# A change to a kernel

A Trainium2 kernel in raw Bass. Each change is traced through the code before it is run; then its result is given, and at the end why.

## The inputs

From the reference program:

~~~python
kernel_name = 'mk_gnn_resnorm_d4_gnn_r64_4f5d85'
~~~

The reference program's inputs, by name, type and shape:

~~~text
x: float32 [100000, 32]
src: int32 [50000]
dst: int32 [50000]
edge_attr_2: float32 [50000, 2]
edge_attr_32: float32 [50000, 32]
node_vec1: float32 [100000, 1]
node_vec1_n2: float32 [100000, 1]
L0_gnn_weight: float32 [25, 32, 32]
L0_gnn_root_weight: float32 [32, 32]
L0_gnn_att_weight: float32 [64]
L0_gnn_bias: float32 [32]
L1_gnn_eps: float32 [5]
L1_gnn_W1: float32 [5, 32, 32]
L1_gnn_b1: float32 [5, 32]
L1_gnn_W2: float32 [5, 32, 32]
L1_gnn_b2: float32 [5, 32]
~~~

## The kernel

This version passes the check below. Parts that the changes do not touch are left out, as marked.

~~~python
from contextlib import ExitStack
import concourse.bass as bass
from concourse import mybir
F32 = mybir.dt.float32
I32 = mybir.dt.int32
ALU = mybir.AluOpType
ACT = mybir.ActivationFunctionType
AX_X = mybir.AxisListType.X
P = 128
G = 4
ROW = G * P
NEG_BIG = -2.0 ** 126
# ... lines 13 to 15 left out
def ds(start, size):
    return bass.ds(start, size)
def wait(eng, sem, value):
    if not (isinstance(value, int) and value <= 0):
        eng.wait_ge(sem, value)
class Chain:
    def __init__(self, eng, sem, per, first=0):
        self.eng, self.sem, self.per, self.first = eng, sem, per, first
        self.base, self.n = first, 0
    def body(self, number):
        self.base, self.n = self.first + number * self.per, 0
# ... lines 27 to 29 left out
    def wait(self, n=None):
        self.eng.wait_ge(self.sem, self.base + (self.n if n is None else n))
def gnn_program(nc, x, src, dst, edge_attr_2, edge_attr_32, node_vec1, node_vec1_n2,
                spline_w, root_w, att_w, bias, gine_eps, gine_w1, gine_b1, gine_w2, gine_b2, out):
    N, D = x.shape
    E = src.shape[0]
    K = 5
    LAST = gine_eps.shape[0] - 1
    assert P % D == 0 and spline_w.shape[0] == K * K
    B = P // D
    COLS = -(-N // P)
    NT = COLS * P
    LASTP = N - (P - 1) * COLS
    HEAD = 112
    STEP = 3 * B
    CH = 4 * STEP
    CHUNKS = COLS // CH
    TAIL = COLS - CHUNKS * CH
    assert CHUNKS % 2 == 0 and 0 < TAIL < CH
    HALF = CHUNKS // 2
    STEPS = [list(range(0, CH, STEP)), list(range(0, TAIL, STEP))]
    NSTEP = CHUNKS * len(STEPS[0]) + len(STEPS[1])
    SLOT_USES = (HALF + 1, HALF)
    MAIN = E // P
    REST = E - MAIN * P
    TILES = -(-(MAIN + 1) // (2 * G)) * 2 * G
# ... lines 56 to 60 left out
    AW = D + 1
# ... lines 62 to 66 left out
    with ExitStack() as ctx:
        def sb(name, shape, dt=F32):
            return ctx.enter_context(nc.sbuf_tensor(name, shape, dt))
        def sem(name):
            return ctx.enter_context(nc.semaphore(name))
        def pair(name):
            return [sem(name + "_0"), sem(name + "_1")]
        xs = sb("xs", [P, COLS, D])
# ... lines 75 to 82 left out
        hat = [sb("hat0", [P, TILES, K]), sb("hat1", [P, TILES, K])]
        ident = sb("ident", [P, P])
# ... lines 85 to 87 left out
        root = sb("root", [P, P + B])
# ... lines 89 to 93 left out
        w1 = sb("w1", [P, P])
        w2 = sb("w2", [P, P])
        b1 = sb("b1", [P, 1])
        b2 = sb("b2", [P, 1])
# ... lines 98 to 106 stand in the diff
        first_at = [sb(f"first_at{k}", [P, G], I32) for k in range(2)]
        key_at = [sb(f"key_at{k}", [P, G]) for k in range(2)]
        st = [sb(f"st{k}", [P, G, SW]) for k in range(2)]
        st_new = [sb(f"st_new{k}", [P, G, SW]) for k in range(2)]
        msg = [sb(f"msg{k}", [P, G, D]) for k in range(2)]
        val = [sb(f"val{k}", [P, G, AW]) for k in range(2)]
        tmax = [sb(f"tmax{k}", [P, 2, G]) for k in range(2)]
        expo = [sb(f"expo{k}", [P, 2, G]) for k in range(2)]
# ... lines 115 to 121 stand in the diff
            if start is not None:
                at[0] = start
            n = 1
            for s in shape:
                n *= s
            v = arena[:, at[0]:at[0] + n]
            at[0] += n
            assert at[0] <= ARENA
            if len(shape) == 2:
                v = v.rearrange("p (a b) -> p a b", a=shape[0])
            if len(shape) == 3:
                v = v.rearrange("p (a b c) -> p a b c", a=shape[0], b=shape[1])
            return v
# ... lines 135 to 137 left out
        z = cut([G, K, D])
        ty = cut([G, K, D])
        zt_a = cut([ROW])
        zt_b = cut([ROW])
        lw = cut([G, D])
        ZERO = 1048
# ... lines 144 to 158 stand in the diff
        zeroed = sem("zeroed")
        x_in = pair("x_in")
        turned, turned_sb, mixed, unmixed = sem("turned"), sem("turned_sb"), sem("mixed"), sem("unmixed")
        rooted = sem("rooted")
        init_stored = pair("init_stored")
        e0 = sem("e0_steps")
        rows_at, keys_at, dst_rows_at = sem("rows_at"), sem("keys_at"), sem("dst_rows_at")
        x_got, st_got = pair("x_got"), pair("st_got")
        z_ready, z_turned, z_turned_sb, y_ready = sem("z_ready"), sem("z_turned"), sem("z_turned_sb"), sem("y_ready")
        y_used, t_ready, t_row, max_ready = sem("y_used"), sem("t_ready"), sem("t_row"), sem("max_ready")
        key_row, apart_ready, same_ready = sem("key_row"), sem("apart_ready"), sem("same_ready")
        expo_in, expo_out, val_ready, sum_ready, st_ready = (sem("expo_in"), sem("expo_out"), sem("val_ready"),
                                                             sem("sum_ready"), sem("st_ready"))
        first_ready = sem("first_ready")
        st_sent = pair("st_sent")
        ge = [None] + [sem(f"e{l}_steps") for l in (1, 2, 3)]
        g_rows_at, g_keys_at, g_firsts_at = sem("g_rows_at"), sem("g_keys_at"), sem("g_firsts_at")
        g_got, attr_in = pair("g_got"), pair("attr_in")
        g_key_row, g_same, g_sent_in, g_relu, g_sum, g_sum_sb = (sem("g_key_row"), sem("g_same"), sem("g_sent_in"),
                                                                 sem("g_relu"), sem("g_sum"), sem("g_sum_sb"))
        agg_sent = pair("agg_sent")
        n_steps = [sem(f"n{l}_steps") for l in range(4)]
        n_in = pair("n_in")
        n_expo_in, n_expo_out, n_share, n_scaled = sem("n_expo_in"), sem("n_expo_out"), sem("n_share"), sem("n_scaled")
        n_y, n_centred, n_squared, n_rstd, n_done = (sem("n_y"), sem("n_centred"), sem("n_squared"), sem("n_rstd"),
                                                     sem("n_done"))
        n_var, n_std = sem("n_var"), sem("n_std")
        n_weighted = sem("n_weighted")
        m_h, m_turned, m_turned_sb, m_hid, m_hid_sb, m_out, m_out_sb, m_back, m_back_used = (
            sem("m_h"), sem("m_turned"), sem("m_turned_sb"), sem("m_hid"), sem("m_hid_sb"), sem("m_out"),
            sem("m_out_sb"), sem("m_back"), sem("m_back_used"))
# ... lines 190 to 201 left out
        def sizes(n, c):
            w = min(STEP, n - c) * D
            assert w % P == 0 or w < P
            return min(P, w), -(-w // P) * P
        def cols(i, s):
            return (2 * i + s) * CH
        def chunks(eng, body):
            body(0, 0, CH)
            body(0, 1, CH)
            with eng.Fori(1, HALF - 1) as i:
                body(i, 0, CH)
                body(i, 1, CH)
# ... lines 214 to 219 stand in the diff
            with eng.Fori(1, NG // 2 - 1) as i:
                body(i, 0)
                body(i, 1)
            body(NG // 2 - 1, 0)
            body(NG // 2 - 1, 1)
# ... lines 225 to 240 left out
        def loaded(l, i, s):
            if l == 0:
                return 32 * (i + 1)
            return 32 * SLOT_USES[s] + 16 * ((l - 1) * SLOT_USES[s] + i + 1)
# ... lines 245 to 251 left out
        def in_layer(l, i, s):
            return l * (CHUNKS + 1) + 2 * i + s
# ... lines 254 to 259 left out
        def _(sp):
# ... lines 261 to 277 left out
            for i in range(K):
                to = w_a[i * D:(i + 1) * D, :, :] if i < B else w_b[:, :, :]
# ... lines 280 to 284 left out
            def load_x(i, s, n):
# ... lines 286 to 289 left out
                to = y[s].rearrange("p c w -> p (c w)")
# ... lines 291 to 293 left out
                if have:
                    sp.dma_start(to[P - 1:P, 0:have * D], x_last[:, ds(c, have * D)]).then_inc(x_in[s], 16)
            def store_init(i, s, n):
                sp.wait_ge(rooted, 2 * i + s + 1)
                c = cols(i, s) * SW
                for t in range(2):
                    sp.dma_start(table(state[t], SW)[:, ds(c, n * SW)],
                                 node_in[s][0][:, 0:n, :].rearrange("p c w -> p (c w)")).then_inc(init_stored[s], 16)
                    if n == TAIL:
                        sp.dma_start(state[t][NT:RT, :].rearrange("(p c) w -> p (c w)", p=P),
                                     node_in[s][0][:, 0:G, :].rearrange("p c w -> p (c w)")).then_inc(init_stored[s], 16)
# ... lines 305 to 309 left out
            with sp.Fori(1, HALF - 1) as i:
                load_and_store(i, 0, CH)
                load_and_store(i, 1, CH)
            load_and_store(HALF - 1, 0, CH)
            load_and_store(HALF - 1, 1, CH)
# ... lines 315 to 323 stand in the diff
                piece = max(n for n in range(1, ZERO + 1) if per % n == 0)
                sp.dma_start(t.rearrange("(p c) w -> p (c w)", p=P).rearrange("p (a b) -> p a b", b=piece),
                             zeros[:, 0:piece].unsqueeze(1).to_broadcast([P, per // piece, piece])).then_inc(zeroed, 16)
            def load_attr(i, k):
                wait(sp, g_relu, 2 * i + k - 1)
                if isinstance(i, int) and (2 * i + k + 1) * G > MAIN:
                    left = MAIN - (2 * i + k) * G
                    sp.dma_start(attr[k][:, 0:left, :], edge_attr_32[0:MAIN * P, :].rearrange(
                        "(p t) w -> p t w", p=P)[:, MAIN - left:MAIN, :]).then_inc(attr_in[k], 16)
                    sp.dma_start(attr[k][0:REST, left, :], edge_attr_32[MAIN * P:E, :]).then_inc(attr_in[k], 16)
                    return
                sp.dma_start(attr[k][:, :, :].rearrange("p t w -> p (t w)"),
                             edge_attr_32[0:MAIN * P, :].rearrange("(p t) w -> p (t w)", p=P)[
# ... lines 337 to 343 stand in the diff
                            sp.dma_start(node_in[s][t][:, 0:n, :].rearrange("p c w -> p (c w)"),
                                         table(state[t], SW)[:, ds(c, n * SW)]).then_inc(n_in[s], 16)
                    else:
                        w = AW if l == 1 else D
                        sp.dma_start(node_in[s][0].rearrange("p c w -> p (c w)")[:, 0:n * w],
                                     table(agg[l], w)[:, ds(cols(i, s) * w, n * w)]).then_inc(n_in[s], 16)
                return body
            def store_nodes(l, i, s, n):
                c = cols(i, s) * D
                if l == 2:
                    sp.wait_ge(n_weighted, 2 * i + s + 1)
                    sp.dma_start(table(xt[3], D)[:, ds(c, n * D)],
                                 node_in[s][1].rearrange("p c w -> p (c w)")[:, 0:n * D]).then_inc(x_stored[s], 16)
                    return
                sp.wait_ge(n_done, in_layer(l, i, s) + 1)
                if l < 3:
                    sp.dma_start(table(xt[l + 1], D)[:, ds(c, n * D)], xs_flat[:, ds(c, n * D)]).then_inc(x_stored[s], 16)
                else:
                    sp.dma_start(out_head[:, ds(c, n * D)], xs_flat[0:HEAD, ds(c, n * D)]).then_inc(out_stored[s], 16)
                    sp.dma_start(out_mid[:, ds(c, n * D)], xs_flat[HEAD:P - 1, ds(c, n * D)]).then_inc(out_stored[s], 16)
            def nodes(l):
# ... lines 365 to 367 left out
                with sp.Fori(1, HALF) as i:
                    for s in range(2):
                        load(i, s, CH)
                        store_nodes(l, i - 1, s, CH)
                load(HALF, 0, TAIL)
                store_nodes(l, HALF - 1, 0, CH)
                store_nodes(l, HALF - 1, 1, CH)
# ... lines 375 to 380 stand in the diff
                nodes(l)
            sp.dma_start(out_last, xs_flat[P - 1:P, 0:LASTP * D]).then_inc(last_stored, 16)
            for s in range(2):
# ... lines 384 to 386 left out
        def _(pool):
# ... lines 388 to 422 left out
                pool.wait_ge(dst_rows_at, k + 1)
                gather_x(k)
            after_initial(pool)
# ... lines 426 to 457 stand in the diff
                    pool.wait_ge(g_rows_at, (l - 1) * NG + 2 * i + k + 1)
                    gather(xg[k], xt[l], src_at[k], g_got[k])
                def body(i, k):
                    g = (l - 1) * NG + 2 * i + k
                    pool.wait_ge(g_sum_sb, g + 1)
                    pool.wait_ge(g_firsts_at, g + 1)
                    wait(pool, agg_sent[1 - k], 16 * G * ((l - 1) * (NG // 2) + i + k))
                    scatter(agg[l], first_at[k], sums[k][:, :, 0:AW if l == 1 else D], agg_sent[k], compute_op=ALU.add)
                    if not is_last(i, k, 2):
                        get(i + 1, k)
# ... lines 468 to 471 left out
                get(0, 1)
                groups(pool, body)
            for l in (1, 2, 3):
# ... lines 475 to 492 stand in the diff
            def stage_keys(i, k, key, done):
                copy(key_at[k][:, :], key[:, ds((2 * i + k) * G, G)]).then_inc(done, 1)
            def stage_src(i, k, done):
                copy(src_at[k][:, :], src_row[:, ds((2 * i + k) * G, G)]).then_inc(done, 1)
# ... lines 497 to 501 left out
            def ahead0(i, k):
# ... lines 503 to 506 left out
                copy(zt_b[0:D, :], psum[0:D, 3, :]).then_inc(z_turned_sb, 1)
            def same0(i, k):
# ... lines 509 to 511 left out
                for a in range(G):
                    last = nc.scalar.activation(same[k][:, a, 0:(a + 1) * P], apart[:, a, 0:(a + 1) * P],
                                                ACT.Identity, bias=one[:, 0:1], scale=-1.0 / NEG_BIG)
                last.then_inc(same_ready, 1)
# ... lines 516 to 530 left out
                    same0(i + k, 1 - k)
            after_initial(act)
            ahead0(0, 0)
# ... lines 534 to 569 stand in the diff
                def prepare(i, k):
                    stage_src(i, k, g_rows_at)
                    stage_keys(i, k, dst_key, g_keys_at)
                def body(i, k):
                    g = (l - 1) * NG + 2 * i + k
                    act.wait_ge(g_got[k], 16 * G * ((l - 1) * (NG // 2) + i + 1))
                    if not is_last(i, k, 2):
                        act.wait_ge(g_key_row, g + 1)
                        act.wait_ge(g_same, g + 1)
                        prepare(i + 1, k)
                    if l == 1:
                        act.wait_ge(g_sent_in, g + 1)
                        wait(act, g_sum, g - 1)
                        nc.scalar.activation(val[k][:, :, 0:D], xg[k][:, :, :], ACT.Relu).then_inc(g_relu, 1)
                    wait(act, agg_sent[k], 16 * G * ((l - 1) * (NG // 2) + i))
                    if l > 1:
                        copy(first_at[k][:, :], dst_first[:, ds((2 * i + k) * G, G)]).then_inc(g_firsts_at, 1)
                    act.wait_ge(g_sum, g + 1)
                    w = AW if l == 1 else D
                    copy(sums[k][:, :, 0:w], bank(6 + k, G * w).rearrange("p (t w) -> p t w", w=w)).then_inc(g_sum_sb, 1)
# ... lines 590 to 595 left out
                after_edges(act, l)
                nodes(l)
        @block.tensor
# ... lines 599 to 622 stand in the diff
                                               ident[:, :])
                return last
            def turn0(i, k):
# ... lines 626 to 631 left out
                for t in range(G):
                    nc.tensor.transpose(psum[:, 2, t * P:(t + 1) * P],
                                        z[:, t, 0:B, :].rearrange("p k d -> p (k d)"), ident[:, :])
                    last = nc.tensor.transpose(psum[0:D, 3, t * P:(t + 1) * P], z[:, t, B, :], ident[:, :])
                last.then_inc(z_turned, 1)
            def spline0(i, k):
# ... lines 638 to 640 left out
                for t in range(G):
# ... lines 642 to 644 left out
                    last = nc.tensor.matmul(o, zt_b[0:D, t * P:(t + 1) * P],
# ... lines 646 to 652 left out
            def sum_shared(k, v, w, done):
                for a in range(G):
                    for b in range(a, G):
                        last = nc.tensor.matmul(psum[:, 6 + k, a * w:(a + 1) * w], same[k][:, b, a * P:(a + 1) * P],
# ... lines 657 to 675 left out
            def edges(l):
# ... lines 677 to 681 left out
                def body(i, k):
                    g = (l - 1) * NG + 2 * i + k
                    if not is_last(i, k, 1):
                        prepare(i + k, 1 - k)
                    pe.wait_ge(g_same, g + 1)
                    if l == 1:
                        pe.wait_ge(g_relu, g + 1)
                    else:
                        pe.wait_ge(g_got[k], 16 * G * ((l - 1) * (NG // 2) + i + 1))
                    wait(pe, g_sum_sb, g - 1)
                    sum_shared(k, val[k] if l == 1 else xg[k], AW if l == 1 else D, g_sum)
# ... lines 693 to 729 stand in the diff
            begin = Chain(dve, setup_steps, 0)
            def link(ins):
                begin.step(ins)
                begin.wait()
            v.memset(src_row[:, MAIN:TILES], -1)
# ... lines 735 to 742 stand in the diff
            for row, key in ((src_row, src_key), (dst_row, dst_key)):
                v.tensor_copy(key[:, :], row[:, :])
# ... lines 745 to 757 left out
            dve.wait_ge(consts_in, 16 * (5 * B + K + 4))
# ... lines 759 to 761 left out
            link(v.tensor_tensor(root[:, 0:P], root[:, 0:P], ident[:, :], ALU.add))
            link(v.tensor_scalar(eps1[:, :], eps1[:, :], 1.0, None, ALU.add))
            for s in range(2):
                link(v.memset(node_in[s][0], 0.0))
                link(v.memset(node_in[s][0][:, :, 1], NEG_BIG))
# ... lines 767 to 778 stand in the diff
                        bias_b[:, :].unsqueeze(1).unsqueeze(1).to_broadcast([P, nb, per, D]), ALU.add)
                    v.tensor_copy(node_in[s][0][:, c:c + w, 0].rearrange("p (b a) -> p b a", b=nb),
                                  o[:, :, P:P + per]).then_inc(unmixed, 1)
                dve.wait_ge(unmixed, step + 1)
# ... lines 783 to 802 left out
            def count_earlier(k):
                for a in range(G):
                    w = (a + 1) * P
                    at = a * (a + 1) // 2 * P
                    last = v.tensor_tensor_reduce(out=junk[:, at:at + w], in0=same[k][:, a, 0:w],
# ... lines 808 to 817 left out
            def apart0(i, k):
# ... lines 819 to 821 left out
                for a in range(G):
                    last = v.tensor_scalar(apart[:, a, :], bank(0), key_at[k][:, a:a + 1], NEG_BIG,
# ... lines 824 to 828 left out
            def message0(i, k):
# ... lines 830 to 832 left out
                for b in range(2):
                    last = v.tensor_tensor(
# ... lines 835 to 848 left out
            def max0(i, k):
                for a in range(G):
                    last = v.tensor_tensor_reduce(out=apart[:, a, :], in0=apart[:, a, :], in1=bank(1), scale=1.0,
# ... lines 852 to 854 left out
            def body0(i, k):
# ... lines 856 to 888 left out
                v.tensor_tensor(st_new[k][:, :, 2:SW], st_new[k][:, :, 2:SW],
                                bank(6 + k, G * AW).rearrange("p (t w) -> p t w", w=AW), ALU.add).then_inc(st_ready, 1)
# ... lines 891 to 902 left out
            max0(0, 0)
            c.first, c.per = c.n, E0_STEPS
# ... lines 905 to 922 stand in the diff
                        v.tensor_tensor(sm(0), a[:, :, 1], sm(2), ALU.subtract)
                        v.tensor_tensor(sm(1), b[:, :, 1], sm(2), ALU.subtract).then_inc(n_expo_in, 1)
                        dve.wait_ge(n_expo_out, 2 * i + s + 1)
                        v.tensor_tensor(sm(5), a[:, :, 2 + D], sm(0), ALU.mult)
                        c.step(v.tensor_tensor(sm(6), b[:, :, 2 + D], sm(1), ALU.mult))
# ... lines 928 to 932 left out
                        c.step(v.reciprocal(sm(2), sm(2)))
                        c.wait()
                        v.tensor_tensor(sm(3), sm(1), sm(2), ALU.mult).then_inc(n_share, 1)
                        c.step(v.tensor_tensor(sm(4), sm(0), sm(2), ALU.mult))
# ... lines 937 to 982 stand in the diff
                nonlocal c
                c = Chain(dve, ge[l], 2)
                def body(i, k):
                    c.body(2 * i + k)
                    g = (l - 1) * NG + 2 * i + k
                    dve.wait_ge(g_key_row, g + 1)
                    wait(dve, g_sum, g - 1)
                    for a in range(G):
                        w = (a + 1) * P
                        last = v.tensor_scalar(same[k][:, a, 0:w], bank(k)[:, 0:w], key_at[k][:, a:a + 1], None,
                                               ALU.is_equal)
                    last.then_inc(g_same, 1)
                    if l == 1:
                        dve.wait_ge(attr_in[k], attr_loaded(i, k))
                        dve.wait_ge(g_got[k], 16 * G * (i + 1))
                        v.tensor_tensor(xg[k][:, :, :], xg[k][:, :, :], attr[k][:, :, :], ALU.add).then_inc(g_sent_in, 1)
                        dve.wait_ge(g_same, g + 1)
                        count_earlier(k)
                        c.wait()
                        wait(dve, agg_sent[k], 16 * G * i)
                        cs = ds((2 * i + k) * G, G)
                        first_edges(k, dst_rel[:, cs], [first_at[k][:, :], dst_first[:, cs]], g_firsts_at)
# ... lines 1005 to 1036 left out
~~~

## The check

Each version is built for the chip and then run in the instruction-level simulator with its race detector on. The run must end, and the outputs must be finite and agree with the reference within bounds. A version can fail by a data race, a semaphore race, a deadlock, NaN or inf, wrong values, a read of memory that it has not written, or a refusal by the build. The simulator fills memory that was never written with NaN and refuses most reads of bytes that still belong to an earlier tile.

## Change 1, to the kernel above

~~~diff
--- before.py
+++ after.py
@@ -98,9 +98,9 @@
         eps1 = sb("eps1", [P, 1])
         one = sb("one", [P, 1])
         ln_eps = sb("ln_eps", [P, 1])
-        cj = sb("cj", [P, COLS])
-        ci = sb("ci", [P, COLS])
-        deg = hat[0][:, :, :].rearrange("p t k -> p (t k)")[:, 0:COLS]
+        cj = hat[0][:, :, :].rearrange("p t k -> p (t k)")[:, 0:COLS]
+        deg = hat[0][:, :, :].rearrange("p t k -> p (t k)")[:, COLS:2 * COLS]
+        ci = hat[1][:, :, :].rearrange("p t k -> p (t k)")[:, 0:COLS]
         xg = [sb(f"xg{k}", [P, G, D]) for k in range(2)]
         src_at = [sb(f"src_at{k}", [P, G], I32) for k in range(2)]
         dst_at = [sb(f"dst_at{k}", [P, G], I32) for k in range(2)]
@@ -115,7 +115,7 @@
         count = [sb(f"count{k}", [P, G]) for k in range(2)]
         attr = [sb(f"attr{k}", [P, G, D]) for k in range(2)]
         sums = [sb(f"sums{k}", [P, G, AW]) for k in range(2)]
-        ARENA = 13952
+        ARENA = 15168
         arena = sb("arena", [P, ARENA])
         at = [0]
         def cut(shape, start=None):
@@ -144,15 +144,14 @@
         zeros = cut([ZERO], ARENA - ZERO)
         node_in = [[cut([CH, SW], 0), cut([CH, SW])], [cut([CH, SW]), cut([CH, SW])]]
         y = [cut([CH, D]), cut([CH, D])]
-        sq = cut([CH, D])
-        xT = [cut([STEP * D]) for _ in range(2)]
-        hT = cut([STEP * D])
-        oT = cut([STEP * D])
+        sq = [cut([CH, D]), cut([CH, D])]
+        xT, hT, oT = ([cut([STEP * D]) for _ in range(2)] for _ in range(3))
         scratch = sb("scratch", [P, B, D])
         small = sb("small", [P, 2, 8, CH])
         psum = ctx.enter_context(nc.psum_tensor("psum", [P, 8, 512], F32))
         pool_consts = sem("pool_consts")
         cleared = sem("cleared")
+        factors_cleared = sem("factors_cleared")
         pool_turns, sp_turns = sem("pool_turns"), sem("sp_turns")
         edges_in, consts_in, nodes_in, last_stored = sem("edges_in"), sem("consts_in"), sem("nodes_in"), sem("last_stored")
         setup, setup_steps = sem("setup"), sem("setup_steps")
@@ -214,6 +213,30 @@
             body(HALF - 1, 0, CH)
             body(HALF - 1, 1, CH)
             body(HALF, 0, TAIL)
+        def before(i, s):
+            if isinstance(i, int) and 2 * i + s == 0:
+                return None
+            return (i, 0, CH) if s else (i - 1, 1, CH)
+        def behind(i, s):
+            if isinstance(i, int) and i == HALF:
+                return None
+            if not s:
+                return (i, 1, CH)
+            return (i + 1, 0, TAIL if isinstance(i, int) and i == HALF - 1 else CH)
+        def steps_at(i, s, n, lag):
+            per = len(STEPS[0])
+            for m in range(len(STEPS[n == TAIL])):
+                number = (2 * i + s) * per + m - lag
+                if isinstance(number, int) and number < 0:
+                    yield None
+                elif m >= lag:
+                    yield number, m % 2, STEPS[0][m], n
+                else:
+                    yield number, (m - lag) % 2, STEPS[0][m - lag], CH
+        def steps_left(lag):
+            for m in range(len(STEPS[1]) - lag, len(STEPS[1])):
+                number = CHUNKS * len(STEPS[0]) + m
+                yield (number, m % 2, STEPS[1][m], TAIL) if m >= 0 else (number, m % 2, STEPS[0][m], CH)
         def groups(eng, body):
             body(0, 0)
             body(0, 1)
@@ -315,9 +338,6 @@
             load_and_store(HALF, 0, TAIL)
             store_init(HALF - 1, 1, CH)
             store_init(HALF, 0, TAIL)
-            for v, to in ((node_vec1, cj), (node_vec1_n2, ci)):
-                sp.dma_start(to[0:P - 1, :], v[0:(P - 1) * COLS, :].rearrange("(p c) a -> p (c a)", p=P - 1)).then_inc(nodes_in, 16)
-                sp.dma_start(to[P - 1:P, 0:LASTP], v[(P - 1) * COLS:N, :].rearrange("(p c) a -> p (c a)", p=1)).then_inc(nodes_in, 16)
             sp.wait_ge(setup, 1)
             for t in agg[1:]:
                 per = RT // P * t.shape[1]
@@ -337,7 +357,7 @@
                                  :, ds((2 * i + k) * (G * D), G * D)]).then_inc(attr_in[k], 16)
             def load_nodes(l):
                 def body(i, s, n):
-                    wait(sp, n_done, in_layer(l, i, s) - 1)
+                    wait(sp, n_centred, in_layer(l, i, s) - 1)
                     if l == 0:
                         c = cols(i, s) * SW
                         for t in range(2):
@@ -375,6 +395,11 @@
                 store_nodes(l, HALF, 0, TAIL)
             after_states(sp)
             nodes(0)
+            sp.wait_ge(factors_cleared, 1)
+            for v, to in ((node_vec1, cj), (node_vec1_n2, ci)):
+                for a, b in ((0, HEAD), (HEAD, P - 1)):
+                    sp.dma_start(to[a:b, :], v[a * COLS:b * COLS, :].rearrange("(p c) a -> p (c a)", p=b - a)).then_inc(nodes_in, 16)
+                sp.dma_start(to[P - 1:P, 0:LASTP], v[(P - 1) * COLS:N, :].rearrange("(p c) a -> p (c a)", p=1)).then_inc(nodes_in, 16)
             groups(sp, load_attr)
             for l in (1, 2, 3):
                 after_edges(sp, l)
@@ -426,32 +451,42 @@
             groups(pool, body0)
             send_states(NG // 2 - 1, 1)
             def nodes(l):
-                def body(i, s, n):
-                    rst = small[:, s, 7, 0:n].unsqueeze(2).to_broadcast([P, n, D])
-                    xc = xs[:, ds(cols(i, s), n), :]
+                def flat(t, n):
+                    return t.rearrange("p c w -> p (c w)")[:, 0:n * D].rearrange("p (c w) -> p c w", w=D)
+                def factor(f, n):
+                    return f.unsqueeze(2).to_broadcast([P, n, D])
+                def scale(i, s, n):
                     if l == 0:
                         pool.wait_ge(n_share, 2 * i + s + 1)
-                        share = small[:, s, 3, 0:n].unsqueeze(2).to_broadcast([P, n, D])
-                        v = node_in[s][1][:, 0:n, 2:2 + D]
-                        nc.gpsimd.tensor_tensor(v, v, share, ALU.mult).then_inc(n_scaled, 1)
-                    if l >= 2:
+                        v, f = node_in[s][1][:, 0:n, 2:2 + D], small[:, s, 3, 0:n]
+                    else:
                         pool.wait_ge(n_in[s], loaded(l, i, s))
-                        if l == 2:
-                            pool.wait_ge(n_share, CHUNKS + 2)
-                        by = deg if l == 2 else ci
-                        v = node_in[s][0].rearrange("p c w -> p (c w)")[:, 0:n * D].rearrange("p (c w) -> p c w", w=D)
-                        nc.gpsimd.tensor_tensor(v, v, by[:, ds(cols(i, s), n)].unsqueeze(2).to_broadcast([P, n, D]),
-                                                ALU.mult).then_inc(n_scaled, 1)
+                        v, f = flat(node_in[s][0], n), (deg if l == 2 else ci)[:, ds(cols(i, s), n)]
+                    nc.gpsimd.tensor_tensor(v, v, factor(f, n), ALU.mult).then_inc(n_scaled, 1)
+                def finish(i, s, n):
+                    x_now = xs[:, ds(cols(i, s), n), :]
                     if l != 2:
                         pool.wait_ge(n_rstd, in_layer(l, i, s) + 1)
-                        nc.gpsimd.tensor_tensor(xc, y[s][:, 0:n, :], rst, ALU.mult).then_inc(n_done, 1)
+                        nc.gpsimd.tensor_tensor(x_now, y[s][:, 0:n, :], factor(small[:, s, 7, 0:n], n),
+                                                ALU.mult).then_inc(n_done, 1)
                     else:
                         pool.wait_ge(n_done, in_layer(l, i, s) + 1)
                         wait(pool, x_stored[s], 16 * (2 * SLOT_USES[s] + i))
-                        v = node_in[s][1].rearrange("p c w -> p (c w)")[:, 0:n * D].rearrange("p (c w) -> p c w", w=D)
-                        nc.gpsimd.tensor_tensor(v, xc, cj[:, ds(cols(i, s), n)].unsqueeze(2).to_broadcast([P, n, D]),
+                        nc.gpsimd.tensor_tensor(flat(node_in[s][1], n), x_now, factor(cj[:, ds(cols(i, s), n)], n),
                                                 ALU.mult).then_inc(n_weighted, 1)
+                def body(i, s, n):
+                    if l == 0:
+                        scale(i, s, n)
+                    if l >= 2 and behind(i, s):
+                        scale(*behind(i, s))
+                    if before(i, s):
+                        finish(*before(i, s))
+                if l == 2:
+                    pool.wait_ge(n_share, CHUNKS + 2)
+                if l >= 2:
+                    scale(0, 0, CH)
                 chunks(pool, body)
+                finish(HALF, 0, TAIL)
             nodes(0)
             def edges(l):
                 def get(i, k):
@@ -475,18 +510,17 @@
                 edges(l)
                 after_edges(pool, l)
                 if l == 2:
-                    pool.wait_ge(nodes_in, 16 * 4)
+                    pool.wait_ge(nodes_in, 16 * 6)
                 nodes(l)
         @block.scalar
         def _(act):
             copy = nc.scalar.copy
             def turned_x(i, s, n):
-                for m, c in enumerate(STEPS[n == TAIL]):
-                    step = (2 * i + s) * len(STEPS[0]) + m
+                for step, k, c, n in steps_at(i, s, n, 0):
                     rows, wide = sizes(n, c)
                     act.wait_ge(turned, step + 1)
                     wait(act, mixed, step - 1)
-                    copy(xT[m % 2][0:rows, 0:wide], psum[0:rows, m % 2, 0:wide]).then_inc(turned_sb, 1)
+                    copy(xT[k][0:rows, 0:wide], psum[0:rows, k, 0:wide]).then_inc(turned_sb, 1)
             act.wait_ge(setup, 1)
             def stage_dst(i, k):
                 copy(dst_at[k][:, :], dst_row[:, ds((2 * i + k) * G, G)]).then_inc(dst_rows_at, 1)
@@ -534,36 +568,64 @@
             same0(0, 0)
             groups(act, body0)
             def nodes(l):
+                def square(i, s, n):
+                    q = in_layer(l, i, s)
+                    act.wait_ge(n_centred, q + 1)
+                    wait(act, n_var, q - 1)
+                    nc.scalar.activation(sq[s][:, 0:n, :], y[s][:, 0:n, :], ACT.Square, scale=D ** -0.5).then_inc(n_squared, 1)
+                def deviation(i, s, n):
+                    act.wait_ge(n_var, in_layer(l, i, s) + 1)
+                    nc.scalar.activation(small[:, s, 7, 0:n], small[:, s, 6, 0:n], ACT.Sqrt,
+                                         bias=ln_eps[:, 0:1]).then_inc(n_std, 1)
+                def turn(step, k, c, n):
+                    rows, wide = sizes(n, c)
+                    act.wait_ge(m_turned, step + 1)
+                    wait(act, m_hid, step - 1)
+                    copy(xT[k][0:rows, 0:wide], psum[0:rows, k, 0:wide]).then_inc(m_turned_sb, 1)
+                def hidden(step, k, c, n):
+                    rows, wide = sizes(n, c)
+                    act.wait_ge(m_hid, step + 1)
+                    wait(act, m_out, step - 1)
+                    nc.scalar.activation(hT[k][0:rows, 0:wide], psum[0:rows, 2 + k, 0:wide], ACT.Relu,
+                                         bias=b1[0:rows, 0:1]).then_inc(m_hid_sb, 1)
+                def result(step, k, c, n):
+                    rows, wide = sizes(n, c)
+                    act.wait_ge(m_out, step + 1)
+                    wait(act, m_back, step - 1)
+                    nc.scalar.activation(oT[k][0:rows, 0:wide], psum[0:rows, 4 + k, 0:wide], ACT.Relu,
+                                         bias=b2[0:rows, 0:1]).then_inc(m_out_sb, 1)
                 def body(i, s, n):
-                    q = in_layer(l, i, s)
                     if l == 0:
                         act.wait_ge(n_expo_in, 2 * i + s + 1)
                         v = small[:, s, 0:2, 0:n]
                         nc.scalar.activation(v, v, ACT.Exp).then_inc(n_expo_out, 1)
-                    if l == 1:
-                        act_mlp(i, s, n)
-                    act.wait_ge(n_centred, q + 1)
-                    wait(act, n_rstd, q)
-                    nc.scalar.activation(sq[:, 0:n, :], y[s][:, 0:n, :], ACT.Square, scale=D ** -0.5).then_inc(n_squared, 1)
-                    act.wait_ge(n_var, q + 1)
-                    nc.scalar.activation(small[:, s, 7, 0:n], small[:, s, 6, 0:n], ACT.Sqrt,
-                                         bias=ln_eps[:, 0:1]).then_inc(n_std, 1)
-                def act_mlp(i, s, n):
-                    for m, c in enumerate(STEPS[n == TAIL]):
-                        step = (2 * i + s) * len(STEPS[0]) + m
-                        rows, wide = sizes(n, c)
-                        act.wait_ge(m_turned, step + 1)
-                        wait(act, m_hid, step - 1)
-                        copy(xT[m % 2][0:rows, 0:wide], psum[0:rows, m % 2, 0:wide]).then_inc(m_turned_sb, 1)
-                        act.wait_ge(m_hid, step + 1)
-                        wait(act, m_out, step)
-                        nc.scalar.activation(hT[0:rows, 0:wide], psum[0:rows, 2, 0:wide], ACT.Relu,
-                                             bias=b1[0:rows, 0:1]).then_inc(m_hid_sb, 1)
-                        act.wait_ge(m_out, step + 1)
-                        wait(act, m_back, step)
-                        nc.scalar.activation(oT[0:rows, 0:wide], psum[0:rows, 3, 0:wide], ACT.Relu,
-                                             bias=b2[0:rows, 0:1]).then_inc(m_out_sb, 1)
-                chunks(act, body)
+                    square(i, s, n)
+                    if before(i, s):
+                        deviation(*before(i, s))
+                def body_mlp(i, s, n):
+                    two = before(i, s) and before(*before(i, s)[:2])
+                    for m, (a, b, c) in enumerate(zip(*(steps_at(i, s, n, lag) for lag in range(3)))):
+                        turn(*a)
+                        if b:
+                            hidden(*b)
+                        if c:
+                            result(*c)
+                        if m == 0 and two:
+                            square(*two)
+                    if two:
+                        deviation(*two)
+                if l == 1:
+                    chunks(act, body_mlp)
+                    for st_ in steps_left(1):
+                        hidden(*st_)
+                    for st_ in steps_left(2):
+                        result(*st_)
+                    for q in ((HALF - 1, 1, CH), (HALF, 0, TAIL)):
+                        square(*q)
+                        deviation(*q)
+                else:
+                    chunks(act, body)
+                    deviation(HALF, 0, TAIL)
             after_states(act)
             nodes(0)
             def edges(l):
@@ -599,24 +661,31 @@
         def _(pe):
             pe.wait_ge(pool_consts, 2)
             pe.wait_ge(setup, 2)
+            def turn_x(step, k, c, n, s):
+                rows, wide = sizes(n, c)
+                wait(pe, turned_sb, step - 1)
+                for b in range(0, wide, P):
+                    last = nc.tensor.transpose(psum[0:rows, k, b:b + P],
+                                               y[s].rearrange("p c w -> p (c w)")[:, c * D + b:c * D + b + rows],
+                                               ident[:, :])
+                last.then_inc(turned, 1)
+            def mix_x(step, k, c, n):
+                rows, wide = sizes(n, c)
+                pe.wait_ge(turned_sb, step + 1)
+                wait(pe, unmixed, step - 1)
+                for b in range(0, wide, P):
+                    o = psum[:, 2 + k, b // P * (P + B):(b // P + 1) * (P + B)]
+                    last = nc.tensor.matmul(o, xT[k][0:rows, b:b + P], root[0:rows, :], start=True, stop=True)
+                last.then_inc(mixed, 1)
             def body_x(i, s, n):
                 pe.wait_ge(x_in[s], x_loaded(i, s))
-                for m, c in enumerate(STEPS[n == TAIL]):
-                    step = (2 * i + s) * len(STEPS[0]) + m
-                    rows, wide = sizes(n, c)
-                    wait(pe, turned_sb, step - 1)
-                    for b in range(0, wide, P):
-                        last = nc.tensor.transpose(psum[0:rows, m % 2, b:b + P],
-                                                   y[s].rearrange("p c w -> p (c w)")[:, c * D + b:c * D + b + rows],
-                                                   ident[:, :])
-                    last.then_inc(turned, 1)
-                    pe.wait_ge(turned_sb, step + 1)
-                    wait(pe, unmixed, step - 1)
-                    for b in range(0, wide, P):
-                        o = psum[:, 2 + m % 2, b // P * (P + B):(b // P + 1) * (P + B)]
-                        last = nc.tensor.matmul(o, xT[m % 2][0:rows, b:b + P], root[0:rows, :], start=True, stop=True)
-                    last.then_inc(mixed, 1)
+                for a, b in zip(steps_at(i, s, n, 0), steps_at(i, s, n, 1)):
+                    turn_x(*a, s)
+                    if b:
+                        mix_x(*b)
             chunks(pe, body_x)
+            for st_ in steps_left(1):
+                mix_x(*st_)
             def rows_of(to, column):
                 for t in range(G):
                     last = nc.tensor.transpose(to[:, t * P:(t + 1) * P], column[:, t:t + 1].to_broadcast([P, P]),
@@ -693,37 +762,49 @@
                 after_nodes(pe, l - 1)
                 prepare(0, 0)
                 groups(pe, body)
+            def turn(step, k, c, n, s):
+                rows, wide = sizes(n, c)
+                wait(pe, m_turned_sb, step - 1)
+                for b in range(0, wide, P):
+                    last = nc.tensor.transpose(
+                        psum[0:rows, k, b:b + P],
+                        node_in[s][1].rearrange("p c w -> p (c w)")[:, c * D + b:c * D + b + rows], ident[:, :])
+                last.then_inc(m_turned, 1)
+            def hidden(step, k, c, n):
+                rows, wide = sizes(n, c)
+                pe.wait_ge(m_turned_sb, step + 1)
+                wait(pe, m_hid_sb, step - 1)
+                nc.tensor.matmul(psum[0:rows, 2 + k, 0:wide], w1[0:rows, 0:rows], xT[k][0:rows, 0:wide],
+                                 start=True, stop=True).then_inc(m_hid, 1)
+            def result(step, k, c, n):
+                rows, wide = sizes(n, c)
+                pe.wait_ge(m_hid_sb, step + 1)
+                wait(pe, m_out_sb, step - 1)
+                nc.tensor.matmul(psum[0:rows, 4 + k, 0:wide], w2[0:rows, 0:rows], hT[k][0:rows, 0:wide],
+                                 start=True, stop=True).then_inc(m_out, 1)
+            def turn_back(step, k, c, n):
+                rows, wide = sizes(n, c)
+                pe.wait_ge(m_out_sb, step + 1)
+                wait(pe, m_back_used, step - 1)
+                for b in range(0, wide, P):
+                    last = nc.tensor.transpose(psum[:, 6 + k, b:b + rows], oT[k][0:rows, b:b + P],
+                                               ident[0:rows, 0:rows])
+                last.then_inc(m_back, 1)
             def mlp(i, s, n):
-                for m, c in enumerate(STEPS[n == TAIL]):
-                    step = (2 * i + s) * len(STEPS[0]) + m
-                    rows, wide = sizes(n, c)
-                    if m == 0:
-                        pe.wait_ge(m_h, 2 * i + s + 1)
-                    wait(pe, m_turned_sb, step - 1)
-                    for b in range(0, wide, P):
-                        last = nc.tensor.transpose(psum[0:rows, m % 2, b:b + P],
-                                                   y[s].rearrange("p c w -> p (c w)")[:, c * D + b:c * D + b + rows],
-                                                   ident[:, :])
-                    last.then_inc(m_turned, 1)
-                    pe.wait_ge(m_turned_sb, step + 1)
-                    wait(pe, m_hid_sb, step)
-                    nc.tensor.matmul(psum[0:rows, 2, 0:wide], w1[0:rows, 0:rows], xT[m % 2][0:rows, 0:wide],
-                                     start=True, stop=True).then_inc(m_hid, 1)
-                    pe.wait_ge(m_hid_sb, step + 1)
-                    wait(pe, m_out_sb, step)
-                    nc.tensor.matmul(psum[0:rows, 3, 0:wide], w2[0:rows, 0:rows], hT[0:rows, 0:wide],
-                                     start=True, stop=True).then_inc(m_out, 1)
-                    pe.wait_ge(m_out_sb, step + 1)
-                    wait(pe, m_back_used, step - 1)
-                    for b in range(0, wide, P):
-                        last = nc.tensor.transpose(psum[:, 4 + m % 2, b:b + rows], oT[0:rows, b:b + P],
-                                                   ident[0:rows, 0:rows])
-                    last.then_inc(m_back, 1)
+                pe.wait_ge(m_h, 2 * i + s + 1)
+                for a, *rest in zip(*(steps_at(i, s, n, lag) for lag in range(4))):
+                    turn(*a, s)
+                    for stage, b in zip((hidden, result, turn_back), rest):
+                        if b:
+                            stage(*b)
             for l in (1, 2, 3):
                 edges(l)
                 if l == 1:
                     after_edges(pe, 1)
                     chunks(pe, mlp)
+                    for lag, stage in ((1, hidden), (2, result), (3, turn_back)):
+                        for st_ in steps_left(lag):
+                            stage(*st_)
         @block.vector
         def _(dve):
             v = nc.vector
@@ -735,8 +816,6 @@
             v.memset(dst_row[:, MAIN:TILES], -1)
             for t in (root, w1, w2):
                 v.memset(t[:, :], 0.0)
-            v.memset(cj[P - 32:P, LASTP:COLS], 0.0)
-            v.memset(ci[P - 32:P, LASTP:COLS], 0.0)
             v.memset(attr2[:, MAIN:TILES, :], 0.0).then_inc(cleared, 1)
             dve.wait_ge(edges_in, 16 * 6)
             dve.wait_ge(pool_consts, 2)
@@ -767,12 +846,11 @@
             dve.sem_inc(setup, 1)
             def root_body(i, s, n):
                 wait(dve, init_stored[s], 32 * i)
-                for m, c in enumerate(STEPS[n == TAIL]):
-                    step = (2 * i + s) * len(STEPS[0]) + m
+                for step, k, c, n in steps_at(i, s, n, 0):
                     w = min(STEP, n - c)
                     nb, per = -(-w // B), min(B, w)
                     dve.wait_ge(mixed, step + 1)
-                    o = psum[:, 2 + m % 2, 0:nb * (P + B)].rearrange("p (b f) -> p b f", f=P + B)
+                    o = psum[:, 2 + k, 0:nb * (P + B)].rearrange("p (b f) -> p b f", f=P + B)
                     v.tensor_tensor(
                         xs[:, ds(cols(i, s) + c, w), :].rearrange("p (b a) d -> p b a d", b=nb),
                         o[:, :, 0:per * D].rearrange("p b (a d) -> p b a d", d=D),
@@ -905,18 +983,14 @@
             groups(dve, body0)
             def nodes(l):
                 c = Chain(dve, n_steps[l], N_STEPS[l])
-                def body(i, s, n):
-                    c.body(2 * i + s)
+                def front(i, s, n):
                     q = in_layer(l, i, s)
                     sm = lambda j: small[:, s, j, 0:n]
                     wide = lambda a: a.unsqueeze(2).to_broadcast([P, n, D])
                     x_now = xs[:, ds(cols(i, s), n), :]
                     yy = y[s][:, 0:n, :]
-                    if l != 2:
-                        wait(dve, n_done, q - 1)
-                    if l < 2:
+                    if l == 0:
                         dve.wait_ge(n_in[s], loaded(l, i, s))
-                    if l == 0:
                         a, b = (t[:, 0:n, :] for t in node_in[s])
                         c.step(v.tensor_tensor(sm(2), a[:, :, 1], b[:, :, 1], ALU.max))
                         c.wait()
@@ -937,46 +1011,69 @@
                         c.wait()
                         c.step(v.tensor_tensor(a[:, :, 2:2 + D], a[:, :, 2:2 + D], wide(sm(4)), ALU.mult))
                         c.wait()
+                        wait(dve, n_done, q - 1)
                         c.step(v.tensor_tensor(yy, a[:, :, 2:2 + D], x_now, ALU.add))
                         c.wait()
                         dve.wait_ge(n_scaled, 2 * i + s + 1)
                         c.step(v.tensor_tensor(yy, yy, b[:, :, 2:2 + D], ALU.add))
+                        c.wait()
                     elif l == 1:
-                        a = node_in[s][0].rearrange("p c w -> p (c w)")[:, 0:n * AW].rearrange("p (c w) -> p c w", w=AW)
-                        v.tensor_copy(deg[:, ds(cols(i, s), n)], a[:, :, D])
-                        v.scalar_tensor_tensor(out=yy, in0=x_now, scalar=eps1[:, 0:1], in1=a[:, :, 0:D],
-                                               op0=ALU.mult, op1=ALU.add).then_inc(m_h, 1)
-                        for m, c0 in enumerate(STEPS[n == TAIL]):
-                            step = (2 * i + s) * len(STEPS[0]) + m
-                            w = min(STEP, n - c0)
+                        wait(dve, n_done, q - 1)
+                        for step, k, c0, n_ in steps_at(i, s, n, 0):
+                            w = min(STEP, n_ - c0)
                             dve.wait_ge(m_back, step + 1)
-                            ins = v.tensor_tensor(
-                                y[s][:, c0:c0 + w, :], psum[:, 4 + m % 2, 0:w * D].rearrange("p (c d) -> p c d", d=D),
-                                xs[:, ds(cols(i, s) + c0, w), :], ALU.add)
-                            ins.then_inc(m_back_used, 1)
+                            v.tensor_tensor(y[s][:, c0:c0 + w, :],
+                                            psum[:, 6 + k, 0:w * D].rearrange("p (c d) -> p c d", d=D),
+                                            xs[:, ds(cols(i, s) + c0, w), :], ALU.add).then_inc(m_back_used, 1)
                         dve.wait_ge(m_back_used, step + 1)
                     else:
                         a = node_in[s][0].rearrange("p c w -> p (c w)")[:, 0:n * D].rearrange("p (c w) -> p c w", w=D)
                         dve.wait_ge(n_scaled, (l - 1) * (CHUNKS + 1) + 2 * i + s + 1)
+                        wait(dve, n_done, q - 1)
                         c.step(v.tensor_tensor(yy, a, x_now, ALU.add))
-                    if l != 1:
                         c.wait()
                     c.step(v.tensor_reduce(sm(5), yy, AX_X, ALU.add))
                     c.wait()
                     c.step(v.tensor_scalar(sm(5), sm(5), 1.0 / D, None, ALU.mult))
                     c.wait()
                     v.tensor_tensor(yy, yy, wide(sm(5)), ALU.subtract).then_inc(n_centred, 1)
+                def back(i, s, n):
+                    q = in_layer(l, i, s)
                     dve.wait_ge(n_squared, q + 1)
-                    v.tensor_reduce(sm(6), sq[:, 0:n, :], AX_X, ALU.add).then_inc(n_var, 1)
+                    v.tensor_reduce(small[:, s, 6, 0:n], sq[s][:, 0:n, :], AX_X, ALU.add).then_inc(n_var, 1)
                     dve.wait_ge(n_std, q + 1)
-                    v.reciprocal(sm(7), sm(7)).then_inc(n_rstd, 1)
+                    v.reciprocal(small[:, s, 7, 0:n], small[:, s, 7, 0:n]).then_inc(n_rstd, 1)
                     if l == 2:
                         dve.wait_ge(n_rstd, q + 1)
-                        v.tensor_tensor(x_now, yy, wide(sm(7)), ALU.mult).then_inc(n_done, 1)
+                        v.tensor_tensor(xs[:, ds(cols(i, s), n), :], y[s][:, 0:n, :],
+                                        small[:, s, 7, 0:n].unsqueeze(2).to_broadcast([P, n, D]),
+                                        ALU.mult).then_inc(n_done, 1)
+                def mlp_input(i, s, n):
+                    dve.wait_ge(n_in[s], loaded(l, i, s))
+                    wait(dve, m_turned, (2 * i + s - 1) * len(STEPS[0]))
+                    a = node_in[s][0].rearrange("p c w -> p (c w)")[:, 0:n * AW].rearrange("p (c w) -> p c w", w=AW)
+                    v.tensor_copy(deg[:, ds(cols(i, s), n)], a[:, :, D])
+                    v.scalar_tensor_tensor(
+                        out=node_in[s][1].rearrange("p c w -> p (c w)")[:, 0:n * D].rearrange("p (c w) -> p c w", w=D),
+                        in0=xs[:, ds(cols(i, s), n), :], scalar=eps1[:, 0:1], in1=a[:, :, 0:D],
+                        op0=ALU.mult, op1=ALU.add).then_inc(m_h, 1)
+                def body(i, s, n):
+                    c.body(2 * i + s)
+                    if l == 1 and behind(i, s):
+                        mlp_input(*behind(i, s))
+                    front(i, s, n)
+                    if before(i, s):
+                        back(*before(i, s))
                     assert c.n == N_STEPS[l]
+                if l == 1:
+                    mlp_input(0, 0, CH)
                 chunks(dve, body)
+                back(HALF, 0, TAIL)
             after_states(dve)
             nodes(0)
+            for f in (cj, ci):
+                last = v.memset(f[P - 32:P, LASTP:COLS], 0.0)
+            last.then_inc(factors_cleared, 1)
             for k in range(2):
                 v.memset(val[k][:, :, D], 1.0)
             def edges(l):
~~~

### Trace

1. Hunks in order.
- `cj`, `deg`, `ci` become slices of `hat0`/`hat1`.
- `ARENA` goes from 13952 to 15168. `sq`, `hT` and `oT` become pairs, and semaphore `factors_cleared` is added.
- New helpers: `before`, `behind`, `steps_at`, `steps_left`.
- SP: the factor loads move after `nodes(0)` (six DMAs), and `load_nodes` waits on `n_centred`.
- Pool: `scale`/`finish` are skewed by a chunk, with `16 * 6` on `nodes_in`.
- ACT: `square`/`deviation` are skewed. The MLP becomes lagged `turn`/`hidden`/`result`.
- PE: `mix_x` lags by one. The MLP lags by 0 to 3 on banks k, 2+k, 4+k, 6+k.
- DVE: `front`/`back`/`mlp_input`. The factor memsets move after `nodes(0)`.

2. Sizes. `edge_attr_32` suggests D=32, so B=4, STEP=12, CH=48, AW=33, SW=35. New arena: 4·48·35=6720, y 3072, sq 3072, six strips of 384=2304, total 15168, exactly `ARENA`. This confirms CH and D. `assert at[0] <= ARENA` holds. Space: +1216 floats for the arena, minus two COLS-wide tensors.

3. The constants bound COLS. `ZERO = 1048` is 8·131, and `piece` is the largest divisor of `RT // P * w` not above 1048. The G extra columns stored in `state[t][NT:RT, :]` give RT/P = COLS+4. With COLS+4 = 786 = 6·131, 786·32 = 24·1048 exactly. So COLS = 782, which 100000 nodes would give. Then CHUNKS=16 (even, as asserted), HALF=8, TAIL=14. The tail steps are [0, 12], the last of width 2, 64 elements, matching the `w < P` branch of `sizes`. Hence `len(STEPS[1])` is 2.

4. Does the arena overlap itself? `zeros` is floats 14120..15167. Pair `hT` is 13632..14399 and `oT` 14400..15167, so both now overlap `zeros`. They are first written in layer 1's nodes, after layer 1's scatters into `agg`, which must follow the clearing. The line where the pool waits on `zeroed` is left out. Setup's `xT` ends at 13632, below `zeros`.

5. Factors. Memsets of `f[P - 32:P, LASTP:COLS]` (columns 686..781) on DVE carry `factors_cleared`, SP waits for 1, and then DMAs write rows 0..111, 112..126 and 127 of each. DVE's queue is strict FIFO, and the increment sits on the second memset. Six increments of 16 meet the pool's `nodes_in` wait of 96, a full total, so no partial count is used. `hat` is an edge-layer-0 operand, and the memsets come after `nodes(0)`.

6. Helpers. For chunk 1, lag 3, m=0, `steps_at` yields number 1, slot (0-3)%2=1, column `STEPS[0][-3]`=12, n=CH: correct. Chunk 0 yields None for negative numbers. `before(8,0)` is (7,1,CH) and `behind(7,1)` is (8,0,TAIL). In the `Fori`, i runs 1..6, so no register trip needs the int tests.

7. Layer 0 flow for chunk q. DVE runs front(q), back(q-1). ACT runs exp(q), square(q), deviation(q-1). Pool runs scale(q), finish(q-1). Front(q) writes `y[s]` after `wait(dve, n_done, q - 1)`, meaning chunk q-2 finished, and finish(q-2) is in pool trip q-1, fed by back(q-2) in DVE trip q-1. Deviation(q-1) follows square(q), which needs only front(q). `sq[s]` reuse is guarded by `n_var >= q-1`. No cycle.

8. `load_nodes` on `n_centred`: chunk q loads once q-2 is centred. In layer 0, front reads both `node_in` buffers before the subtract, after `n_scaled` and `c.wait()`. In layer 1 slot 0 is read earlier still, by `mlp_input`. Closed by the increment on the centring subtract.

9. Layer 1, middle chunk q. DVE trip q-1 runs mlp_input(q), front(q-1), back(q-2). Front(q-1) needs `m_back` of step 4q-1. PE issues turn_back(4q-1) at m=2 of mlp(q), after result(4q). ACT at m=1 has done result(4q-1) and hidden(4q), so this proceeds. ACT's `deviation(*two)` for q-2 stands after m=3 and needs back(q-2), which then runs. A full chunk therefore moves. `node_in[s][1]` reuse is closed by `wait(dve, m_turned, (2 * i + s - 1) * len(STEPS[0]))`.

10. But is m=2 present in the tail? With two steps (64 and 65), m is only 0 and 1. PE in mlp(8,0):
- m=0: turn 64, hidden 63, result 62, turn_back 61.
- m=1: turn 65, hidden 64, result 63, turn_back 62.

Turn_back(63) is therefore postponed. `steps_left(1)` gives hidden(65), `steps_left(2)` gives result(64), result(65), and only then does `steps_left(3)` give turn_back(63).

11. ACT in body_mlp(8,0): `two` is (7,0,CH), chunk 14.
- m=0: turn 64, hidden 63, result 62, square(14).
- m=1: turn 65, hidden 64, result 63.
- Then `deviation(*two)` with `act.wait_ge(n_var, in_layer(l, i, s) + 1)`, the count that chunk 14's reduction supplies.

ACT's hidden(65) comes only afterwards, in `for st_ in steps_left(1)`.

12. DVE in body(7,1), chunk 15: mlp_input(16), front(15), then back(14). Front(15) runs steps 60..63, and for 63 does `dve.wait_ge(m_back, step + 1)`, that is 64, supplied only by turn_back(63).

13. Who moves? PE is at result(65) with `pe.wait_ge(m_hid_sb, step + 1)` = 66, which only ACT's hidden(65) gives. ACT is at deviation(14), waiting for `n_var` from DVE's back(14). DVE is at front(15), waiting for turn_back(63), which PE issues after result(65). The three wait on each other. Could `n_var` reach that count otherwise? Its only printed increment is in `back`, run in chunk order, so no.

14. Would another tail length escape? Three tail steps would place turn_back(63) at m=2 inside mlp, ahead of the blocked result, so the cycle depends on the inferred 14 columns. One tail step blocks too, since result(63) would then follow the deviation on ACT.

15. Remaining places. Layers 2 and 3 on the pool prime scale(0), then run scale(q+1), finish(q-1), and front(q) finds `n_scaled` ready. Chain counts in layer 1 stay at two. Layer 1's PSUM pairs fill banks 0..7, each reuse guarded by a step-1 wait.

16. Weighing: no earlier build refusal or race follows from the printed lines. Layer 1's tail stops on every schedule with a two-step tail, so the forecast is a deadlock among PE, ACT and DVE. The remaining doubt is the inferred COLS.

Verdict before the run: it deadlocks (chance of passing: 10 in 100).

### Result

The version failed with a data race.

~~~text
RaceCondition: Single-core race (core 0)
WRITE(arena) without proper synchronization with prior op READ(arena) which is PE instruction #7, but this WRITE is only synchronized with PE instructions through #6.
Prior Instruction I-2935 :  PE Matmult wait:S[turned_sb]>=1 out=[dt.float32@psum_set+1536:[[4096, 128], [1, 132]]] in=[dt.float32@root_set:[[132, 128], [1, 132]], dt.float32@arena_set+13248:[[15168, 128], [1, 128]]] start_tensor_calc=True stop_tensor_calc=True tile_size=(128, 128) tile_position=(0, 0) 
Current Instruction I-1850 : ACT TensorCopy wait:S[turned]>=2 out=[dt.float32@arena_set+13248:[[15168, 128], [1, 384]]] in=[dt.float32@psum_set+512:[[4096, 128], [1, 384]]]  update:S[turned_sb]++1
~~~

## Trying a fix

ACT's copy for step 1 (`turned>=2`) overwrites `xT[1]`, arena 13248. `wait(act, mixed, step - 1)` is `mixed>=0`, so no wait. It is ordered through PE #6, the step 0 and 1 transposes, but #7 is step 0's mix, waiting `turned_sb>=1`, and reads 13248 into bank 3. Step 0 belongs in slot 0: arena 12864, bank 2. In `steps_at` the added branch `m >= lag` subtracts `lag` from the number but yields `m % 2` and `STEPS[0][m]`. Slot and column must be lagged there, for every lagged caller; a stronger wait would keep the wrong data. `steps_left` is correct.

Steps 10 to 13 hold too: PE drains `result(65)` before `turn_back(63)`. A repair can interleave PE's drain by step, so DVE and then ACT can move.

~~~diff
--- before.py
+++ after.py
@@ -231,5 +231,5 @@
                     yield None
                 elif m >= lag:
-                    yield number, m % 2, STEPS[0][m], n
+                    yield number, (m - lag) % 2, STEPS[0][m - lag], n
                 else:
                     yield number, (m - lag) % 2, STEPS[0][m - lag], CH
@@ -803,7 +803,8 @@
                     after_edges(pe, 1)
                     chunks(pe, mlp)
-                    for lag, stage in ((1, hidden), (2, result), (3, turn_back)):
-                        for st_ in steps_left(lag):
-                            stage(*st_)
+                    for m in range(3):
+                        for lag, stage in ((1, hidden), (2, result), (3, turn_back)):
+                            if m < lag:
+                                stage(*list(steps_left(lag))[m])
         @block.vector
         def _(dve):
~~~

Step 0 now mixes from `xT[0]` into bank 2, so each step-1 wait guards its own slot. PE's drain becomes hidden 65, result 64, turn_back 63, result 65, turn_back 64, turn_back 65. Turn_back(63) needs ACT's result(63), issued before `deviation(14)`, so DVE reaches back(14) and ACT then supplies hidden(65). Counts and space stay unchanged. The remaining risk is left-out waits around the moved factors and the `zeros` overlap, which the early race may have hidden. Chance of passing: 77 in 100.

The patched version passed the check.

The run confirms that the two hunks together build, finish without a race and agree with the reference; the patched version was not run on a chip. The `steps_at` hunk cures the fault and adds no order. The `turn_back` interleave gives up no stage or overlap of the change. No run tested either hunk alone, so the deadlock that the second removes rests on the recount and on the inferred two-step tail.

## Why change 1 failed

The rule that decides the case: a `step - 1` wait guards a pair of alternating slots only if producer and consumer use the same slot for each step number. Before the change, PE's transpose and matmul shared one loop's `m`, and ACT's copy took the same `m % 2` in its own loop, so slot and step agreed.

The second rule: a drain of lagged stages must not put a stage behind one that, through the other engines' program order, waits for that stage. `turn_back(63)` may not stand behind `result(65)`, whose input ACT supplies only after `deviation` of chunk 14. Before the change, PE finished each step's transpose back before it began the next.

A chip would be harmed on any timing (not run): by the code, step 0's `xT[0]` is not what its matmul reads, and DVE takes step 0 from bank 2 while the matmul wrote bank 3.

The trace in hindsight. Step 6 stopped short. It tried `steps_at` only at lag 3, m=0, which takes the `else` branch and is indeed correct, and at chunk 0's negative numbers. The `elif m >= lag` branch was never evaluated at a nonzero lag. At lag 1, m=1 it gives number 0, slot 1, column 12, against `turn_x`'s slot 0 for step 0. Step 7 went on to layer 0's nodes, so no step walked the setup pass `body_x`, the first place where a lagged step runs.

Step 15's claim that each PSUM reuse is guarded fails for the same reason: in that branch lags 1 and 3 swap the slot. Step 16's statement that no earlier race follows is therefore false.

The deadlock of steps 10 to 14 holds on recount, given the inferred two-step tail; it was never seen in a run, since the race stopped the failing version in setup. The patched version lacks it: its drain issues hidden(65), result(64) and turn_back(63) before result(65), so DVE's wait for `m_back` 64 can be met.

To carry over. When a loop is software-pipelined by a lag, evaluate every branch of the index helper at a nonzero lag, and check that step number, buffer slot and column all name the same step in producer and consumer. Then walk the drain of the last steps against the other engines' program order.
